# Transformer blocks with Nyström attention, windowed attention and mixture-of-experts layers

A Trainium2 kernel in raw Bass, and a series of changes to it. Each change is traced through the code, then its result is given.

The kernel keeps the residual `x` in SBUF and runs six sublayers over it: `ffn0`, `attn0`, `ffn0`, `ffn1`, `attn1`, `ffn1`. Each sublayer starts with `layernorm_T`, which normalises `x` and leaves its transpose in `xnT`; the expert layers then stream weights through two `wbuf` buffers, while `attn0` builds landmark kernels and applies a Newton iteration for the pseudo-inverse. `skew` traces the stages of successive items as a software pipeline over the eight PSUM banks, and `loop` wraps the expert and Newton loops. All order between engines is written by hand: `mark` attaches a semaphore increment to an instruction, `need` makes an engine wait for a count, and `chained` does both on one engine.

## The inputs

The reference program's inputs, by name, type and shape:

~~~text
L0_attn_x: float32 [4, 512, 128]
L0_attn_w_qkv: float32 [128, 384]
L0_attn_w_proj: float32 [128, 128]
L0_ffn_Wg: float32 [8, 128, 128]
L0_ffn_Wu: float32 [8, 128, 128]
L0_ffn_Wd: float32 [8, 128, 128]
L0_ffn_Wr: float32 [128, 8]
L0_ffn_temperature: float32 [1]
L1_attn_Wq: float32 [128, 128]
L1_attn_bq: float32 [128]
L1_attn_Wk: float32 [128, 128]
L1_attn_bk: float32 [128]
L1_attn_Wv: float32 [128, 128]
L1_attn_bv: float32 [128]
L1_attn_Wo: float32 [128, 128]
L1_attn_bo: float32 [128]
L1_ffn_router_w: float32 [32, 128]
L1_ffn_router_bias: float32 [32]
L1_ffn_gate_w: float32 [32, 128, 128]
L1_ffn_up_w: float32 [32, 128, 128]
L1_ffn_down_w: float32 [32, 128, 128]
L1_ffn_sgate_w: float32 [512, 128]
L1_ffn_sup_w: float32 [512, 128]
L1_ffn_sdown_w: float32 [128, 512]
~~~

## The kernel

This version passes the check below.

~~~python
import math
from contextlib import ExitStack, contextmanager
import numpy as np
import concourse.bass as bass
from concourse import mybir
F32 = mybir.dt.float32
U32 = mybir.dt.uint32
ALU = mybir.AluOpType
ACT = mybir.ActivationFunctionType
AX = mybir.AxisListType.X
P = 128
class Track:
    def __init__(self, sem, step=1):
        self.sem, self.step = sem, step
        self.base, self.local, self.per_iter, self.i = 0, 0, None, None
    def now(self):
        if self.i is None:
            return self.sem, self.base + self.local
        return self.sem, self.i * self.per_iter + (self.base + self.local)
    def mark(self, instruction):
        instruction.then_inc(self.sem, self.step)
        self.local += self.step
        return self.now()
def need(engine, *values):
    for sem, value in values:
        if sem is not None and not (isinstance(value, int) and value <= 0):
            engine.wait_ge(sem, value)
def skew(n, *stages):
    for t in range(n + len(stages) - 1):
        for k, stage in enumerate(stages):
            if 0 <= t - k < n:
                stage(t - k)
@contextmanager
def loop(nc, count, marks):
    with nc.Fori(0, count) as i:
        for t, n in marks.items():
            t.base, t.local, t.per_iter, t.i = t.base + t.local, 0, n * t.step, i
        yield i
        wrong = {t.sem.name: t.local // t.step for t, n in marks.items() if t.local != n * t.step}
        assert not wrong, f"marks per iteration: {wrong}"
        for t in marks:
            t.base, t.local, t.i = t.base + count * t.per_iter, 0, None
def build(nc, a, out):
    B, S, D = a["x"].shape
    T = B * S
    NT = T // P
    TB = S // P
    GW = 4 * P
    NG = T // GW
    PE, DVE, SCL, POOL, SP = nc.tensor, nc.vector, nc.scalar, nc.gpsimd, nc.sync
    with ExitStack() as ctx:
        tracks = {}
        def sb(name, shape, dt=F32):
            return ctx.enter_context(nc.sbuf_tensor(name, shape, dt))
        def track(name, step=1):
            if name not in tracks:
                tracks[name] = Track(ctx.enter_context(nc.semaphore(name)), step)
            return tracks[name]
        for name in LOOP_TRACKS:
            t = track(name, 16 if "load" in name else 1)
            SP.sem_inc(t.sem, t.step)
            t.local = t.step
        nc.all_engine_barrier()
        bank = [ctx.enter_context(nc.psum_tensor(f"bank{n}", [P, 512], F32)) for n in range(8)]
        x = sb("x", [P, NT, D])
        xn = sb("xn", [P, NT, D])
        xnT = sb("xnT", [P, T])
        ident = sb("ident", [P, P])
        ident2 = sb("ident2", [P, 64])
        headmask = sb("headmask", [P, 16])
        blockones = sb("blockones", [P, P])
        iota_e = sb("iota_e", [P, 32])
        stats = sb("stats", [P, NT, 6])
        mv = sb("mv", [P, NT, 2])
        rstd = sb("rstd", [P, NT])
        s_x = track("x_loaded", 16)
        s_w = track("small_loaded", 16)
        s_c = track("const_pool")
        s_cv = track("const_dve")
        xr = a["x"].rearrange("b (t p) d -> p (b t) d", p=P)
        s_x.mark(SP.dma_start(x[:, :, :], xr))
        def load(name, shape, src):
            t = sb(name, shape)
            s_w.mark(SCL.dma_start(t[:], src))
            return t
        Wr0 = load("Wr0", [D, 8], a["Wr"])
        temp = load("temp", [P, 1], a["temp"].rearrange("(o a) -> o a", o=1).broadcast_to([P, 1]))
        wqkv = load("wqkv", [D, 3 * D], a["wqkv"])
        wproj = load("wproj", [D, D], a["wproj"])
        Wr1 = load("Wr1", [D, 32], a["WrT"])
        rbias = load("rbias", [P, 32], a["rbias"].rearrange("(o a) -> o a", o=1).broadcast_to([P, 32]))
        wq1, wk1, wv1, wo1 = (load(n, [D, D], a[n]) for n in ("Wq", "Wk", "Wv", "Wo"))
        bq1, bk1 = (load(n, [D, 1], a[n].rearrange("(d o) -> d o", o=1)) for n in ("bq", "bk"))
        bv1, bo1 = (load(n, [P, D], a[n].rearrange("(o d) -> o d", o=1).broadcast_to([P, D])) for n in ("bv", "bo"))
        s_c.mark(POOL.memset(ident[:, :], 0.0))
        s_c.mark(POOL.memset(ident2[:, :], 0.0))
        s_c.mark(POOL.memset(headmask[:, :], 1.0))
        s_c.mark(POOL.iota(iota_e[:, :], pattern=[[1, 32]], base=0, channel_multiplier=0,
                           allow_small_or_imprecise_dtypes=True))
        need(POOL, s_c.now())
        s_c.mark(POOL.affine_select(out=ident[:, :], in_=ident[:, :], compare_op=ALU.not_equal, fill=1.0,
                                    base=0, pattern=[[-1, P]], channel_multiplier=1))
        for base in (0, -64):
            s_c.mark(POOL.affine_select(out=ident2[:, :], in_=ident2[:, :], compare_op=ALU.not_equal, fill=1.0,
                                        base=base, pattern=[[-1, 64]], channel_multiplier=1))
            need(POOL, s_c.now())
        s_c.mark(POOL.affine_select(out=headmask[:, :], in_=headmask[:, :], compare_op=ALU.is_ge, fill=0.0,
                                    base=0, pattern=[[-8, 16]], channel_multiplier=1))
        need(POOL, s_c.now())
        s_c.mark(POOL.affine_select(out=headmask[:, :], in_=headmask[:, :], compare_op=ALU.is_ge, fill=0.0,
                                    base=7, pattern=[[8, 16]], channel_multiplier=-1))
        mhalf = sb("mhalf", [P, NT])
        s_c.mark(POOL.memset(mhalf[:, :], -0.5))
        s_cv.mark(DVE.memset(blockones[0:64, 0:64], 1.0))
        s_cv.mark(DVE.memset(blockones[0:64, 64:P], 0.0))
        s_cv.mark(DVE.memset(blockones[64:P, 0:64], 0.0))
        s_cv.mark(DVE.memset(blockones[64:P, 64:P], 1.0))
        need(DVE, s_w.now())
        s_cv.mark(DVE.reciprocal(temp[:, 0:1], temp[:, 0:1]))
        for e in (PE, SCL, DVE):
            need(e, s_c.now(), s_cv.now(), s_w.now(), s_x.now())
        need(POOL, s_cv.now(), s_w.now(), s_x.now())
        s_res = track("x_updated")
        s_ln = {n: track(f"ln_{n}") for n in ("stats", "pow", "norm", "transposed", "evacuated")}
        def layernorm_T(updated, banks=(bank[6], bank[7])):
            done, pow_at = [None] * NG, [None] * NG
            def statistics(g):
                ts = range(4 * g, 4 * g + 4)
                need(DVE, updated[g])
                for t in ts:
                    v = s_ln["stats"].mark(DVE.bn_stats(out=stats[:, t, :], in_=x[:, t, :]))
                need(DVE, v)
                for t in ts:
                    v = s_ln["stats"].mark(DVE.bn_aggr(out=mv[:, t, :], in_=stats[:, t, :]))
                need(DVE, v)
                r = rstd[:, 4 * g:4 * g + 4]
                need(POOL, s_ln["stats"].mark(DVE.tensor_scalar(r, mv[:, 4 * g:4 * g + 4, 1], 1e-5, None, ALU.add)))
                pow_at[g] = s_ln["pow"].mark(POOL.tensor_tensor(r, r, mhalf[:, 4 * g:4 * g + 4], ALU.pow))
            def normalise(g):
                need(DVE, pow_at[g])
                if g == 0:
                    need(DVE, s_ln["transposed"].now())
                for t in range(4 * g, 4 * g + 4):
                    v = s_ln["norm"].mark(DVE.tensor_scalar(xn[:, t, :], x[:, t, :], mv[:, t, 0:1], rstd[:, t:t + 1],
                                                            ALU.subtract, ALU.mult))
                b = banks[g % 2]
                need(PE, v, updated[g], done[g - 2] if g > 1 else (None, 0))
                for t in range(4 * g, 4 * g + 4):
                    last = PE.transpose(b[:, t % 4 * P:(t % 4 + 1) * P], xn[:, t, :], ident[:, :])
                need(SCL, s_ln["transposed"].mark(last))
                done[g] = s_ln["evacuated"].mark(SCL.copy(xnT[:, g * GW:(g + 1) * GW], b[:, :]))
            skew(NG, statistics, normalise)
            return done
        wbuf = [sb(f"wbuf{p}", [P, 3, P]) for p in range(2)]
        sg = [sb(f"sg{p}", [P, GW]) for p in range(2)]
        hT = [sb(f"hT{p}", [P, GW]) for p in range(2)]
        wtab = sb("wtab", [P, NT, 36])
        def expert_loop(E, weights, tag, ready):
            ld = [track(f"expert_load{p}", 16) for p in range(2)]
            gate, up, down = track("expert_gate"), track("expert_up"), track("expert_down")
            silu, hid, acc = track("expert_silu"), track("expert_hidden"), s_res
            psG, psU, psO = bank[0:2], bank[2:4], bank[4:6]
            def load(e, p):
                need(SP, down.now())
                ld[p].mark(SP.dma_start(wbuf[p][:, :, :], weights[bass.ds(e, 1), :, :, :]
                                        .rearrange("o p k n -> p (o k) n")))
            def gate_up(p, g, q, gate_free, up_free, hid_loaded):
                cols = slice(g * GW, (g + 1) * GW)
                need(PE, gate_free, hid_loaded)
                gate.mark(PE.matmul(psG[q][:, :], wbuf[p][:, 0, :], xnT[:, cols], start=True, stop=True))
                need(PE, up_free)
                up.mark(PE.matmul(psU[q][:, :], wbuf[p][:, 1, :], xnT[:, cols], start=True, stop=True))
            def finish(e, p, g, q, gate_at, up_at, sg_free, hT_free, acc_before):
                need(SCL, gate_at, sg_free)
                s = silu.mark(SCL.activation(sg[q][:, :], psG[q][:, :], ACT.Silu))
                need(DVE, s, up_at, hT_free)
                h = hid.mark(DVE.tensor_tensor(hT[q][:, :], sg[q][:, :], psU[q][:, :], ALU.mult))
                need(PE, h, acc_before)
                for j in range(4):
                    last = PE.matmul(psO[q][:, j * P:(j + 1) * P], hT[q][:, j * P:(j + 1) * P],
                                     wbuf[p][:, 2, :], start=True, stop=True)
                d = down.mark(last)
                return d
            def add(e, g, q, d):
                need(DVE, d)
                for j in range(4):
                    t = 4 * g + j
                    last = DVE.scalar_tensor_tensor(out=x[:, t, :], in0=psO[q][:, j * P:(j + 1) * P],
                                                    scalar=wtab[:, t, bass.ds(e, 1)], in1=x[:, t, :],
                                                    op0=ALU.mult, op1=ALU.add)
                return acc.mark(last)
            load(0, 0)
            load(1, 1)
            need(PE, ready)
            need(DVE, *([ready]))
            gate_up(0, 0, 0, (None, 0), (None, 0), ld[0].now())
            def body(i, last_pair):
                G = [gate.now()]
                U = [up.now()]
                SI, HI, AC = [silu.now()], [hid.now()], [acc.now()]
                DN = [down.now()]
                loaded1 = ld[1].now()
                for s in range(8):
                    p, g, q = s // 4, s % 4, s % 2
                    e = i * 2 + p
                    last_step = last_pair and s == 7
                    if not last_step:
                        n = s + 1
                        if n == 4:
                            hl = loaded1
                        elif n == 8:
                            hl = ld[0].now()
                        else:
                            hl = (None, 0)
                        gate_up(0 if n in range(4) or n == 8 else 1, n % 4, n % 2, SI[-1], HI[-1], hl)
                        G.append(gate.now())
                        U.append(up.now())
                    d = finish(e, p, g, q, G[s], U[s], HI[-2] if len(HI) > 1 else HI[0],
                               DN[-2] if len(DN) > 1 else DN[0], AC[-2] if len(AC) > 1 else AC[0])
                    SI.append(silu.now())
                    HI.append(hid.now())
                    DN.append(d)
                    AC.append(add(e, g, q, d))
                    if s in (3, 7) and not last_pair:
                        load(i * 2 + 2 + p, p)
                return AC[-NG:]
            with loop(nc, E // 2 - 1, {gate: 8, up: 8, down: 8, silu: 8, hid: 8, acc: 8, ld[0]: 1, ld[1]: 1}) as i:
                body(i, False)
            return body(E // 2 - 1, True)
        r = {n: sb(f"r_{n}", [P, NT, 32]) for n in ("a", "b", "c", "d")}
        top = sb("top", [P, NT, 8])
        topi = sb("topi", [P, NT, 8], U32)
        topf = sb("topf", [P, NT, 8])
        red = {n: sb(f"red_{n}", [P, NT]) for n in ("a", "b", "c", "d")}
        def chained(tr, engine, instruction):
            v = tr.mark(instruction)
            need(engine, v)
            return v
        def logits(W, E, xT_at, tag):
            pe = track("route_logits")
            need(PE, *xT_at)
            for t in range(NT):
                last = PE.matmul(bank[2][:, t * E:(t + 1) * E], xnT[:, t * P:(t + 1) * P], W[:, :],
                                 start=True, stop=True)
            return pe.mark(last)
        def bcast(ap2, n):
            return ap2.unsqueeze(2).broadcast_to([P, NT, n])
        def top_mask(tr, scores, E, k, mask, tmp):
            for t in range(NT):
                v = tr.mark(DVE.max(out=top[:, t, :], in_=scores[:, t, 0:E]))
            need(DVE, v)
            for t in range(NT):
                v = tr.mark(DVE.max_index(out=topi[:, t, :], in_max=top[:, t, :], in_values=scores[:, t, 0:E]))
            need(DVE, v)
            chained(tr, DVE, DVE.tensor_copy(topf[:, :, :], topi[:, :, :]))
            io = iota_e[:, 0:E].unsqueeze(1).broadcast_to([P, NT, E])
            for n in range(k):
                dst = mask if n == 0 else tmp
                chained(tr, DVE, DVE.tensor_tensor(dst[:, :, 0:E], io, bcast(topf[:, :, n], E), ALU.is_equal))
                if n:
                    chained(tr, DVE, DVE.tensor_tensor(mask[:, :, 0:E], mask[:, :, 0:E], tmp[:, :, 0:E], ALU.add))
        def ffn0(tag, updated):
            E = 8
            CENTER, LOWER, UPPER = 1.0 / math.e, 0.5 - math.log(4.0 / 3.0), 0.5
            xT = layernorm_T(updated)
            dv, ac = track(f"route_dve"), track(f"route_act")
            lg = logits(Wr0, E, xT, tag)
            z, inh, w, fb = (r[n][:, :, 0:E] for n in "abcd")
            ps = bank[2][:, 0:NT * E].rearrange("p (t e) -> p t e", e=E)
            need(DVE, lg)
            v = dv.mark(DVE.tensor_scalar(z, ps, temp[:, 0:1], None, ALU.mult))
            need(SCL, v)
            v = ac.mark(SCL.activation(z, z, ACT.Exp, scale=-1.0))
            need(DVE, v)
            c = lambda ins: chained(dv, DVE, ins)
            c(DVE.tensor_scalar(z, z, 1.0, None, ALU.add))
            c(DVE.reciprocal(inh, z))
            c(DVE.tensor_scalar(z, inh, CENTER, None, ALU.subtract))
            c(DVE.tensor_scalar(w, z, -1.0, None, ALU.mult))
            v = c(DVE.tensor_tensor(z, z, w, ALU.max))
            need(SCL, v)
            ac.mark(SCL.activation(w, z, ACT.Exp, scale=-10.0))
            v = ac.mark(SCL.activation(fb, z, ACT.Exp, scale=-1.0 / 0.3))
            need(DVE, v)
            c(DVE.tensor_scalar(z, inh, LOWER, None, ALU.is_ge))
            c(DVE.tensor_tensor(w, w, z, ALU.mult))
            c(DVE.tensor_scalar(z, inh, UPPER, None, ALU.is_le))
            c(DVE.tensor_tensor(w, w, z, ALU.mult))
            c(DVE.tensor_reduce(out=red["a"][:, :], in_=w, axis=AX, op=ALU.add))
            c(DVE.tensor_scalar(red["a"][:, :], red["a"][:, :], 1e-8, None, ALU.is_lt))
            c(DVE.tensor_scalar(red["b"][:, :], red["a"][:, :], -1.0, 1.0, ALU.mult, ALU.add))
            top_mask(dv, r["d"], E, 2, r["a"], r["b"])
            c(DVE.tensor_tensor(fb, fb, z, ALU.mult))
            c(DVE.tensor_reduce(out=red["c"][:, :], in_=fb, axis=AX, op=ALU.add))
            c(DVE.tensor_scalar(red["c"][:, :], red["c"][:, :], 1e-8, None, ALU.max))
            c(DVE.reciprocal(red["c"][:, :], red["c"][:, :]))
            c(DVE.tensor_tensor(red["c"][:, :], red["c"][:, :], red["a"][:, :], ALU.mult))
            c(DVE.tensor_tensor(fb, fb, bcast(red["c"][:, :], E), ALU.mult))
            c(DVE.tensor_tensor(w, w, bcast(red["b"][:, :], E), ALU.mult))
            c(DVE.tensor_tensor(w, w, fb, ALU.add))
            c(DVE.tensor_reduce(out=red["c"][:, :], in_=w, axis=AX, op=ALU.add))
            c(DVE.tensor_scalar(red["c"][:, :], red["c"][:, :], 1e-8, None, ALU.max))
            c(DVE.reciprocal(red["c"][:, :], red["c"][:, :]))
            c(DVE.tensor_scalar(red["c"][:, :], red["c"][:, :], 0.5, None, ALU.mult))
            v = c(DVE.tensor_tensor(wtab[:, :, 0:E], w, bcast(red["c"][:, :], E), ALU.mult))
            return expert_loop(E, a["ffn0_w"], tag, v)
        def ffn1(tag, updated):
            E = 32
            xT = layernorm_T(updated)
            dv, ac = track(f"route_dve"), track(f"route_act")
            lg = logits(Wr1, E, xT, tag)
            z, w, sc = (r[n][:, :, :] for n in "abd")
            ps = bank[2][:, 0:NT * E].rearrange("p (t e) -> p t e", e=E)
            need(DVE, lg)
            c = lambda ins: chained(dv, DVE, ins)
            c(DVE.tensor_tensor(z, ps, rbias[:, :].unsqueeze(1).broadcast_to([P, NT, E]), ALU.add))
            c(DVE.tensor_reduce(out=red["a"][:, :], in_=z, axis=AX, op=ALU.max))
            v = c(DVE.tensor_tensor(z, z, bcast(red["a"][:, :], E), ALU.subtract))
            need(SCL, v)
            v = ac.mark(SCL.activation(z, z, ACT.Exp))
            need(DVE, v)
            c(DVE.tensor_reduce(out=red["a"][:, :], in_=z, axis=AX, op=ALU.add))
            c(DVE.reciprocal(red["a"][:, :], red["a"][:, :]))
            c(DVE.tensor_tensor(sc, z, bcast(red["a"][:, :], E), ALU.mult))
            top_mask(dv, r["d"], E, 4, r["a"], r["b"])
            c(DVE.tensor_tensor(sc, sc, z, ALU.mult))
            c(DVE.tensor_reduce(out=red["a"][:, :], in_=sc, axis=AX, op=ALU.add))
            c(DVE.tensor_scalar(red["a"][:, :], red["a"][:, :], 1e-12, None, ALU.max))
            c(DVE.reciprocal(red["a"][:, :], red["a"][:, :]))
            c(DVE.tensor_scalar(red["a"][:, :], red["a"][:, :], 0.5, None, ALU.mult))
            c(DVE.tensor_tensor(wtab[:, :, 0:E], sc, bcast(red["a"][:, :], E), ALU.mult))
            v = c(DVE.memset(wtab[:, :, E:E + 4], 0.5))
            return expert_loop(E + 4, a["ffn1_w"], tag, v)
        H, HD, M = 16, 8, 64
        NK = H // 2
        R = S // M
        qT, kT = sb("qT", [P, T]), sb("kT", [P, T])
        v_sb = sb("v_sb", [P, NT, D])
        klm, qlm = sb("klm", [P, B, M]), sb("qlm", [P, B, M])
        QB, KB = sb("QB", [P, B, H * M]), sb("KB", [P, B, H * M])
        m1 = [sb(f"m1_{p}", [P, NK]) for p in range(2)]
        r1 = sb("r1", [P, NK, 2])
        E3, E3T = sg, hT
        m3, s3 = sb("m3", [P, B, NK]), sb("s3", [P, B, NK])
        m2, s2, rden = sb("m2", [P, NK]), sb("s2", [P, NK]), sb("rden", [P, B, NK])
        Kc = [sb(f"Kc{b}", [P, NK, M]) for b in range(2)]
        KTbd, KTc = sb("KTbd", [P, NK, P]), sb("KTc", [P, NK, M])
        Kbd, Abd, Pbd = ([sb(f"{n}{b}", [P, NK, P]) for b in range(B)] for n in ("Kbd", "Abd", "Pbd"))
        E1 = [Abd[2 + p][:, :, :].rearrange("p k m -> p (k m)") for p in range(2)]
        E1T = [Pbd[p] for p in range(2)]
        Tc = [sb(f"Tc{b}", [P, NK, M]) for b in range(B)]
        Ac = sb("Ac", [P, NK, M])
        y = sb("y", [P, B, NK, HD])
        WC = 2 * HD + 2
        WB = sb("WB", [P, B, NK, WC])
        sv = [sb(f"sv{p}", [P, D]) for p in range(2)]
        svT = [sb(f"svT{p}", [P, D]) for p in range(2)]
        I7, I15, I13 = sb("I7", [P, M]), sb("I15", [P, M]), sb("I13", [P, M])
        pe, dv, ac, po = track("attn_pe"), track("attn_dve"), track("attn_act"), track("attn_pool")
        newton = [{n: track(f"newton{b}_{n}") for n in ("pe", "dve", "act", "y")} for b in range(B)]
        def V(ins):
            return chained(dv, DVE, ins)
        def m8(ap2):
            return ap2.unsqueeze(2).broadcast_to([P, NK, M])
        def pv(b):
            return b[:, :].rearrange("p (k m) -> p k m", m=M)
        def pairs(ap2):
            return ap2.unsqueeze(1).broadcast_to([P, NK, M])
        def attn0_constants():
            for b in range(B):
                for t in (Kbd[b], Abd[b], Pbd[b]):
                    chained(po, POOL, POOL.memset(t[:, :, :], 0.0))
            chained(po, POOL, POOL.memset(WB[:, :, :, :], 0.0))
            need(POOL, po.now())
            chained(po, POOL, POOL.memset(WB[0:64, :, :, 2 * HD:2 * HD + 1], 1.0))
            v = chained(po, POOL, POOL.memset(WB[64:P, :, :, 2 * HD + 1:WC], 1.0))
            for t, f in ((I7, 7.0), (I15, 15.0), (I13, 3.25)):
                dv.mark(DVE.tensor_scalar(t[:, :], ident2[:, :], f, None, ALU.mult))
            need(DVE, dv.now(), v)
            need(SCL, dv.now(), v)
            need(PE, dv.now(), v)
        def attn0(updated):
            xT = layernorm_T(updated)
            for e in (DVE, SCL, PE, POOL):
                need(e, updated[-1])
            q_at, k_at, v_at, QB_at, KB_at, klm_at, proj = ([None] * B for _ in range(7))
            free = {}
            def project(b):
                cols = slice(b * S, (b + 1) * S)
                bq, bk, bv = bank[3 * (b % 2)], bank[3 * (b % 2) + 1], bank[3 * (b % 2) + 2]
                need(PE, xT[b], *free.get(b - 2, ()))
                pq = pe.mark(PE.matmul(bq[:, :], wqkv[:, 0:D], xnT[:, cols], start=True, stop=True))
                pk = pe.mark(PE.matmul(bk[:, :], wqkv[:, D:2 * D], xnT[:, cols], start=True, stop=True))
                for j in range(TB):
                    t = b * TB + j
                    last = PE.matmul(bv[:, j * P:(j + 1) * P], xnT[:, t * P:(t + 1) * P], wqkv[:, 2 * D:3 * D],
                                     start=True, stop=True)
                pvv = pe.mark(last)
                need(SCL, pq)
                q_at[b] = ac.mark(SCL.mul(qT[:, cols], bq[:, :], HD ** -0.5))
                need(DVE, pk)
                k_at[b] = dv.mark(DVE.tensor_copy(kT[:, cols], bk[:, :]))
                need(SCL, pvv)
                v_at[b] = ac.mark(SCL.copy(v_sb[:, b * TB:(b + 1) * TB, :], bv[:, :].rearrange("p (j d) -> p j d", d=D)))
                free[b] = (q_at[b], k_at[b], v_at[b])
            def landmarks(b):
                cols = slice(b * S, (b + 1) * S)
                need(DVE, q_at[b], k_at[b])
                for src, lm in ((qT, qlm), (kT, klm)):
                    dv.mark(DVE.tensor_reduce(out=lm[:, b, :], in_=src[:, cols].rearrange("p (m r) -> p m r", r=R), axis=AX, op=ALU.add))
                need(DVE, dv.now())
                for lm in (qlm, klm):
                    klm_at[b] = dv.mark(DVE.tensor_scalar(lm[:, b, :], lm[:, b, :], 1.0 / R, None, ALU.mult))
                need(DVE, dv.now())
                need(POOL, dv.now())
                hm = headmask[:, :].unsqueeze(2).broadcast_to([P, H, M])
                for eng, tr, lm, dst, at in ((DVE, dv, qlm, QB, QB_at), (POOL, po, klm, KB, KB_at)):
                    at[b] = chained(tr, eng, eng.tensor_tensor(dst[:, b, :].rearrange("p (h m) -> p h m", m=M),
                                                      lm[:, b, :].unsqueeze(1).broadcast_to([P, H, M]), hm, ALU.mult))
            skew(B, project, landmarks)
            Qp = lambda b, k: QB[:, b, k * 2 * M:(k + 1) * 2 * M]
            e3_at, e3T_free, s_free, t_free, sc_at, tr_at, kv_done = {}, {}, {}, {}, {}, {}, {}
            bankK, bank2 = bank[4], bank[5]
            fronts = (q_at[-1], k_at[-1], v_at[-1])
            def scores3(i):
                b, k = divmod(i, NK)
                need(PE, QB_at[b], k_at[b], s_free.get(i - 2, fronts[0]), fronts[1], fronts[2])
                sc_at[i] = pe.mark(PE.matmul(bank[i % 2][:, :], Qp(b, k), kT[:, b * S:(b + 1) * S], start=True, stop=True))
                need(DVE, sc_at[i])
                v = dv.mark(DVE.tensor_reduce(out=m3[:, b, k:k + 1], in_=bank[i % 2][:, :], axis=AX, op=ALU.max, negate=True))
                need(SCL, v, tr_at.get(i - 2, (None, 0)))
                e3_at[i] = s_free[i] = ac.mark(SCL.activation(E3[i % 2][:, :], bank[i % 2][:, :], ACT.Exp,
                                                              bias=m3[:, b, k:k + 1], accum_out=s3[:, b, k:k + 1]))
            def transpose3(i):
                b, k = divmod(i, NK)
                bt = bank[2 + i % 2]
                need(PE, e3_at[i], t_free.get(i - 2, (None, 0)))
                for j in range(TB):
                    last = PE.transpose(bt[:, j * P:(j + 1) * P], E3[i % 2][:, j * P:(j + 1) * P], ident[:, :])
                tr_at[i] = pe.mark(last)
                eng, tr = ((SCL, ac), (DVE, dv))[i % 2]
                need(eng, tr_at[i], kv_done.get(i - 2, (None, 0)))
                cp = SCL.copy(E3T[i % 2][:, :], bt[:, :]) if eng is SCL else DVE.tensor_copy(E3T[i % 2][:, :], bt[:, :])
                t_free[i] = tr.mark(cp)
            def values3(i):
                b, k = divmod(i, NK)
                need(PE, t_free[i])
                for j in range(TB):
                    last = PE.matmul(bankK[:, (b * NK + k) * 16:(b * NK + k + 1) * 16], E3T[i % 2][:, j * P:(j + 1) * P],
                                     v_sb[:, b * TB + j, k * 16:(k + 1) * 16], start=(j == 0), stop=(j == TB - 1))
                kv_done[i] = pe.mark(last)
            k2 = {}
            def kernel2(i):
                b, step = divmod(i, NK)
                kc = Kc[b % 2]
                if step == 0:
                    need(PE, k2.get("free2", fronts[2]), klm_at[b])
                    for k in range(NK):
                        last = PE.matmul(bank2[:, k * M:(k + 1) * M], Qp(b, k), klm[:, b, :], start=True, stop=True)
                    need(DVE, pe.mark(last), k2.get("bd", (None, 0)))
                    V(DVE.tensor_reduce(out=m2[:, :], in_=pv(bank2), axis=AX, op=ALU.max))
                    k2["sub"] = dv.mark(DVE.tensor_tensor(kc[:, :, :], pv(bank2), m8(m2[:, :]), ALU.subtract))
                elif step == 1:
                    need(SCL, k2["sub"])
                    k2["exp"] = ac.mark(SCL.activation(kc[:, :, :], kc[:, :, :], ACT.Exp))
                elif step == 2:
                    need(DVE, k2["exp"])
                    V(DVE.tensor_reduce(out=s2[:, :], in_=kc[:, :, :], axis=AX, op=ALU.add))
                    V(DVE.reciprocal(s2[:, :], s2[:, :]))
                    k2["K"] = dv.mark(DVE.tensor_tensor(kc[:, :, :], kc[:, :, :], m8(s2[:, :]), ALU.mult))
                    need(POOL, k2["K"])
                    chained(po, POOL, POOL.tensor_copy(Kbd[b][0:64, :, 0:M], kc[0:64]))
                    k2["bd"] = chained(po, POOL, POOL.tensor_copy(Kbd[b][64:P, :, M:P], kc[64:P]))
                elif step == 4:
                    need(PE, k2["K"], k2["bd"], k2["sub"], k2.get("ktfree", (None, 0)))
                    k2["sum"] = pe.mark(PE.matmul(bank2[:, :], blockones[:, :], kc[:, :, :], start=True, stop=True))
                    for k in range(NK):
                        last = PE.transpose(bank[6 + k // 4][:, k % 4 * P:(k % 4 + 1) * P], Kbd[b][:, k, :], ident[:, :])
                    k2["kt"] = pe.mark(last)
                    need(DVE, k2["sum"])
                    V(DVE.tensor_reduce(out=rden[:, b, :], in_=pv(bank2), axis=AX, op=ALU.max))
                    k2["rden"] = V(DVE.reciprocal(rden[:, b, :], rden[:, b, :]))
                    need(SCL, k2["kt"], k2.get("afree", (None, 0)))
                    for h in range(2):
                        k2["ktbd"] = k2["ktfree"] = ac.mark(SCL.copy(KTbd[:, 4 * h:4 * h + 4, :],
                                                                     bank[6 + h][:, :].rearrange("p (k m) -> p k m", m=P)))
                elif step == 5:
                    need(POOL, k2["ktbd"])
                    chained(po, POOL, POOL.tensor_copy(KTc[0:64, :, :], KTbd[0:64, :, 0:M]))
                    k2["ktc"] = chained(po, POOL, POOL.tensor_copy(KTc[64:P, :, :], KTbd[64:P, :, M:P]))
                elif step == 7:
                    need(PE, k2["ktc"], k2["rden"])
                    for k in range(NK):
                        last = PE.matmul(bank2[:, k * M:(k + 1) * M], KTbd[:, k, :], KTc[:, k, :], start=True, stop=True)
                    k2["afree"] = pe.mark(last)
                    need(DVE, k2["afree"], k2.get("Abd", (None, 0)))
                    k2["free2"] = V(DVE.tensor_tensor(Ac[:, :, :], pv(bank2), m8(rden[:, b, :]), ALU.mult))
                    need(POOL, k2["free2"])
                    chained(po, POOL, POOL.tensor_copy(Abd[b][0:64, :, 0:M], Ac[0:64]))
                    k2["Abd"] = chained(po, POOL, POOL.tensor_copy(Abd[b][64:P, :, M:P], Ac[64:P]))
                    V(DVE.scalar_tensor_tensor(out=Tc[b][:, :, :], in0=Ac[:, :, :], scalar=-1.0, in1=pairs(I7[:, :]),
                                               op0=ALU.mult, op1=ALU.add))
            skew(B * NK, scores3, transpose3, values3, kernel2)
            need(DVE, kv_done[B * NK - 1], ac.now())
            V(DVE.reciprocal(s3[:, :, :], s3[:, :, :]))
            kv = bankK[:, :].rearrange("p (g d) -> p g d", d=2 * HD)
            for h in range(2):
                rows = slice(64 * h, 64 * h + 64)
                y_at = V(DVE.tensor_tensor(y[rows, :, :, :].rearrange("p b k d -> p (b k) d"), kv[rows, :, HD * h:HD * h + HD],
                                           s3[rows, :, :].rearrange("p b k -> p (b k)").unsqueeze(2).broadcast_to([64, B * NK, HD]), ALU.mult))
            need(PE, y_at, k2["Abd"], dv.now())
            need(SCL, y_at, k2["Abd"])
            need(DVE, k2["Abd"])
            def newton_step(last_step):
                pe_ = [n["pe"] for n in newton]
                for b in range(B):
                    n = newton[b]
                    need(PE, n["dve"].now(), n["act"].now())
                for c, diag in ((-1.0, I15), (-0.25, I13)):
                    for b in range(B):
                        n = newton[b]
                        need(PE, n["dve"].now())
                        for k in range(NK):
                            last = PE.matmul(bank[b][:, k * M:(k + 1) * M], Abd[b][:, k, :], Tc[b][:, k, :], start=True, stop=True)
                        need(DVE, n["pe"].mark(last))
                        n["dve"].mark(DVE.scalar_tensor_tensor(out=Tc[b][:, :, :], in0=pv(bank[b]), scalar=c, in1=pairs(diag[:, :]),
                                                               op0=ALU.mult, op1=ALU.add))
                        if diag is I13:
                            need(SCL, n["dve"].now(), n["y"].now())
                            SCL.copy(Pbd[b][0:64, :, 0:M], Tc[b][0:64])
                            n["act"].mark(SCL.copy(Pbd[b][64:P, :, M:P], Tc[b][64:P]))
                for b in range(B):
                    n = newton[b]
                    if not last_step:
                        need(PE, n["dve"].now())
                        for k in range(NK):
                            last = PE.matmul(bank[b][:, k * M:(k + 1) * M], Abd[b][:, k, :], Tc[b][:, k, :], start=True, stop=True)
                        at = n["pe"].mark(last)
                        need(DVE, at, n["act"].now())
                        n["dve"].mark(DVE.scalar_tensor_tensor(out=Tc[b][:, :, :], in0=pv(bank[b]), scalar=-1.0, in1=pairs(I7[:, :]),
                                                               op0=ALU.mult, op1=ALU.add))
                    need(PE, n["act"].now())
                    for k in range(NK):
                        last = PE.matmul(bank[4 + b][:, k * HD:(k + 1) * HD], Pbd[b][:, k, :], y[:, b, k, :], start=True, stop=True)
                    n["y"].mark(last)
                    need(SCL, n["y"].now())
                    ymark = SCL.copy(y[:, b, :, :], bank[4 + b][:, 0:NK * HD].rearrange("p (k d) -> p k d", d=HD))
                    if not last_step:
                        need(SCL, n["dve"].now())
                        SCL.copy(Abd[b][0:64, :, 0:M], pv(bank[b])[0:64])
                        n["act"].mark(SCL.copy(Abd[b][64:P, :, M:P], pv(bank[b])[64:P]))
                    else:
                        n["act"].mark(ymark)
            marks = {t: c for n in newton for t, c in ((n["pe"], 3), (n["dve"], 3), (n["act"], 2), (n["y"], 1))}
            with loop(nc, 5, marks):
                newton_step(False)
            newton_step(True)
            for b in range(B):
                need(PE, newton[b]["act"].now())
                for k in range(NK):
                    last = PE.matmul(bank[4 + b][:, k * HD:(k + 1) * HD], Kbd[b][:, k, :], y[:, b, k, :], start=True, stop=True)
                need(DVE, pe.mark(last))
                kv = bank[4 + b][:, 0:NK * HD].rearrange("p (k d) -> p k d", d=HD)
                for h in range(2):
                    rows = slice(64 * h, 64 * h + 64)
                    WB_at = dv.mark(DVE.tensor_tensor(WB[rows, b, :, HD * h:HD * h + HD], kv[rows, :, :],
                                                      rden[rows, b, :].unsqueeze(2).broadcast_to([64, NK, HD]), ALU.mult))
            need(PE, dv.now(), *(n["dve"].now() for n in newton))
            e1_at, h_free, c_done, t1_free, sv_done, sv_free, svT_done, svT_ev, pr_done = ({} for _ in range(9))
            def scores1(t):
                b, j = divmod(t, TB)
                need(PE, KB_at[b], q_at[b])
                for h in range(2):
                    i = 2 * t + h
                    need(PE, h_free.get(i - 3, (None, 0)))
                    at = pe.mark(PE.matmul(bank[i % 3][:, :], qT[:, t * P:(t + 1) * P], KB[:, b, h * 512:(h + 1) * 512], start=True, stop=True))
                    need(DVE, at, c_done.get(t - 2, (None, 0)))
                    V(DVE.tensor_reduce(out=m1[h][:, :], in_=pv(bank[i % 3]), axis=AX, op=ALU.max))
                    h_free[i] = dv.mark(DVE.tensor_tensor(E1[t % 2][:, h * 512:(h + 1) * 512].rearrange("p (k m) -> p k m", m=M),
                                                          pv(bank[i % 3]), m8(m1[h][:, :]), ALU.subtract))
                    need(SCL, h_free[i])
                    e1_at[t] = ac.mark(SCL.activation(E1[t % 2][:, h * 512:(h + 1) * 512], E1[t % 2][:, h * 512:(h + 1) * 512], ACT.Exp))
            def transpose1(t):
                need(PE, e1_at[t])
                for h in range(2):
                    need(PE, t1_free.get((t - 1, h), (None, 0)))
                    for k in range(4):
                        last = PE.transpose(bank[3 + h][:, k * P:(k + 1) * P], E1[t % 2][:, (4 * h + k) * P:(4 * h + k + 1) * P], ident[:, :])
                    c_done[t] = pe.mark(last)
                    need(SCL, c_done[t], sv_done.get(t - 2, (None, 0)))
                    t1_free[t, h] = ac.mark(SCL.copy(E1T[t % 2][:, 4 * h:4 * h + 4, :], bank[3 + h][:, :].rearrange("p (k t) -> p k t", t=P)))
            def values1(t):
                b = t // TB
                need(PE, t1_free[t, 1], sv_free.get(t - 1, (None, 0)))
                for k in range(NK):
                    last = PE.matmul(bank[5][:, k * WC:(k + 1) * WC], E1T[t % 2][:, k, :], WB[:, b, k, :], start=True, stop=True)
                sv_done[t] = pe.mark(last)
                o = bank[5][:, 0:NK * WC].rearrange("p (k c) -> p k c", c=WC)
                need(DVE, sv_done[t], svT_done.get(t - 2, (None, 0)))
                V(DVE.reciprocal(r1[:, :, :], o[:, :, 2 * HD:WC]))
                sv_free[t] = dv.mark(DVE.tensor_tensor(sv[t % 2][:, :].rearrange("p (k h d) -> p k h d", h=2, d=HD),
                                                       o[:, :, 0:2 * HD].rearrange("p k (h d) -> p k h d", d=HD),
                                                       r1[:, :, :].unsqueeze(3).broadcast_to([P, NK, 2, HD]), ALU.mult))
            def transpose_sv(t):
                need(PE, sv_free[t], svT_ev.get(t - 1, (None, 0)))
                svT_done[t] = pe.mark(PE.transpose(bank[6][:, 0:P], sv[t % 2][:, :], ident[:, :]))
                need(SCL, svT_done[t], pr_done.get(t - 2, (None, 0)))
                svT_ev[t] = ac.mark(SCL.copy(svT[t % 2][:, :], bank[6][:, 0:P]))
            res = {}
            def output(t):
                need(PE, svT_ev[t], res.get(t - 1, (None, 0)))
                pr_done[t] = pe.mark(PE.matmul(bank[7][:, 0:D], svT[t % 2][:, :], wproj[:, :], start=True, stop=True))
                need(DVE, pr_done[t])
                res[t] = s_res.mark(DVE.tensor_tensor(x[:, t, :], bank[7][:, 0:D], x[:, t, :], ALU.add))
            skew(NT, scores1, transpose1, values1, transpose_sv, output)
            return [res[TB * b + TB - 1] for b in range(B)]
        NW = 2 * S // P - 1
        Ew = [sb(f"Ew{p}", [P, P]) for p in range(3)]
        EwT = [sb(f"EwT{p}", [P, P]) for p in range(2)]
        mw, sw = sb("mw", [P, B * NW]), sb("sw", [P, B * NW])
        bqs = sb("bqs", [P, 1])
        oT = [sb(f"oT{p}", [P, S]) for p in range(2)]
        ORDER = [w for w in range(0, NW, 2)] + [w for w in range(1, NW, 2)]
        def attn1(updated):
            SC = 1.0 / math.sqrt(8.0)
            xT = layernorm_T(updated)
            for e in (DVE, SCL, PE, POOL):
                need(e, updated[-1])
            vw = QB
            V(DVE.tensor_scalar(bqs[:, :], bq1[:, :], SC, None, ALU.mult))
            need(SCL, dv.now())
            q_at, k_at, v_at = ([None] * B for _ in range(3))
            def project(b):
                cols = slice(b * S, (b + 1) * S)
                need(PE, xT[b])
                if b:
                    need(PE, q_at[b - 1], k_at[b - 1])
                pq = pe.mark(PE.matmul(bank[0][:, :], wq1[:, :], xnT[:, cols], start=True, stop=True))
                pk = pe.mark(PE.matmul(bank[1][:, :], wk1[:, :], xnT[:, cols], start=True, stop=True))
                need(SCL, pq)
                q_at[b] = ac.mark(SCL.activation(qT[:, cols], bank[0][:, :], ACT.Identity, bias=bqs[:, 0:1], scale=SC))
                need(SCL, pk)
                k_at[b] = ac.mark(SCL.activation(kT[:, cols], bank[1][:, :], ACT.Identity, bias=bk1[:, 0:1]))
                for g, n in ((0, 4), (1, NW - 4)):
                    bk = bank[2 + 2 * (b % 2) + g]
                    if b > 1:
                        need(PE, v_at[b - 2])
                    for w in range(n):
                        c = b * S + (4 * g + w) * 64
                        last = PE.matmul(bk[:, w * P:(w + 1) * P], xnT[:, c:c + P], wv1[:, :], start=True, stop=True)
                    need(DVE, pe.mark(last))
                    v_at[b] = dv.mark(DVE.tensor_tensor(vw[:, b, 4 * g * D:(4 * g + n) * D].rearrange("p (w d) -> p w d", d=D),
                                                        bk[:, 0:n * P].rearrange("p (w d) -> p w d", d=D),
                                                        bv1[:, :].unsqueeze(1).broadcast_to([P, n, D]), ALU.add))
            for b in range(B):
                project(b)
            need(PE, dv.now(), ac.now())
            s_at, n_at, t_at, c_at, o_at, res = ({} for _ in range(6))
            def scores(i):
                b, n = divmod(i, NW)
                w = ORDER[n]
                win = slice(b * S + w * 64, b * S + w * 64 + P)
                bs, e = bank[i % 2], Ew[i % 3]
                need(PE, s_at.get(i - 2, (None, 0)))
                need(DVE, pe.mark(PE.matmul(bs[:, 0:P], qT[:, win], kT[:, win], start=True, stop=True)))
                v = dv.mark(DVE.tensor_reduce(out=mw[:, i:i + 1], in_=bs[:, 0:P], axis=AX, op=ALU.max, negate=True))
                need(SCL, v, t_at.get(i - 3, (None, 0)))
                s_at[i] = ac.mark(SCL.activation(e[:, :], bs[:, 0:P], ACT.Exp, bias=mw[:, i:i + 1], accum_out=sw[:, i:i + 1]))
            def normalise(i):
                e = Ew[i % 3]
                need(DVE, s_at[i])
                V(DVE.reciprocal(sw[:, i:i + 1], sw[:, i:i + 1]))
                n_at[i] = dv.mark(DVE.tensor_scalar(e[:, :], e[:, :], sw[:, i:i + 1], None, ALU.mult))
            def transposed(i):
                need(PE, n_at[i], c_at.get(i - 2, (None, 0)))
                t_at[i] = pe.mark(PE.transpose(bank[2 + i % 2][:, 0:P], Ew[i % 3][:, :], ident[:, :]))
                need(SCL, t_at[i], o_at.get(i - 2, (None, 0)))
                c_at[i] = ac.mark(SCL.copy(EwT[i % 2][:, :], bank[2 + i % 2][:, 0:P]))
            ev = {}
            def values(i):
                b, n = divmod(i, NW)
                w = ORDER[n]
                bo = bank[4 + b % 2]
                need(PE, c_at[i], ev.get(b - 2, (None, 0)))
                o_at[i] = pe.mark(PE.matmul(bo[:, w * 64:w * 64 + P], vw[:, b, w * D:(w + 1) * D], EwT[i % 2][:, :],
                                            start=(n == 0), stop=(n == NW - 1), skip_group_check=True))
                if n == NW - 1:
                    need(SCL, o_at[i], res.get(b - 2, (None, 0)))
                    o = oT[b % 2]
                    SCL.copy(o[:, 0:64], bo[:, 0:64])
                    SCL.mul(o[:, 64:S - 64], bo[:, 64:S - 64], 0.5)
                    ev[b] = ac.mark(SCL.copy(o[:, S - 64:S], bo[:, S - 64:S]))
            def output(i):
                b, n = divmod(i, NW)
                if n != NW - 1:
                    return
                bo = bank[6 + b % 2]
                need(PE, ev[b], res.get(b - 2, (None, 0)))
                for j in range(TB):
                    last = PE.matmul(bo[:, j * P:(j + 1) * P], oT[b % 2][:, j * P:(j + 1) * P], wo1[:, :], start=True, stop=True)
                need(DVE, pe.mark(last))
                xs = x[:, b * TB:(b + 1) * TB, :]
                V(DVE.tensor_tensor(xs, bo[:, :].rearrange("p (j d) -> p j d", d=D), xs, ALU.add))
                res[b] = s_res.mark(DVE.tensor_tensor(xs, xs, bo1[:, :].unsqueeze(1).broadcast_to([P, TB, D]), ALU.add))
            skew(B * NW, scores, normalise, transposed, values, output)
            return [res[b] for b in range(B)]
        attn0_constants()
        up = [s_x.now()] * NG
        up = ffn0("f0a", up)
        up = attn0(up)
        up = ffn0("f0b", up)
        up = ffn1("f1a", up)
        up = attn1(up)
        up = ffn1("f1b", up)
        s_out = track("stored", 16)
        need(SP, s_res.now())
        s_out.mark(SP.dma_start(out.rearrange("b (t p) d -> p (b t) d", p=P), x[:, :, :]))
        need(SP, s_out.now())
LOOP_TRACKS = ("expert_load0 expert_load1 expert_gate expert_up expert_down expert_silu expert_hidden x_updated "
               + " ".join(f"newton{b}_{n}" for b in range(4) for n in ("pe", "dve", "act", "y"))).split()
_X = "x wqkv wproj Wr temp WrT rbias Wq Wk Wv Wo bq bk bv bo ffn0_w ffn1_w".split()
def kernel(**inputs):
    import numpy as _np
    import concourse.bacc as _bacc
    from concourse import mybir as _mybir
    from concourse.bass_utils import run_bass_kernel_spmd as _run
    i = {k: _np.asarray(v) for k, v in inputs.items()}
    t = lambda w: w.transpose(0, 2, 1)
    rows = lambda w: w.reshape(4, P, w.shape[1])
    g0, u0, d0 = (i[f"L0_ffn_{n}"] for n in ("Wg", "Wu", "Wd"))
    g1 = _np.concatenate([t(i["L1_ffn_gate_w"]), t(rows(i["L1_ffn_sgate_w"]))])
    u1 = _np.concatenate([t(i["L1_ffn_up_w"]), t(rows(i["L1_ffn_sup_w"]))])
    d1 = _np.concatenate([t(i["L1_ffn_down_w"]), i["L1_ffn_sdown_w"].T.reshape(4, P, P)])
    a = {
        "x": i["L0_attn_x"], "wqkv": i["L0_attn_w_qkv"], "wproj": i["L0_attn_w_proj"],
        "Wr": i["L0_ffn_Wr"], "temp": i["L0_ffn_temperature"],
        "WrT": i["L1_ffn_router_w"].T, "rbias": i["L1_ffn_router_bias"],
        "Wq": i["L1_attn_Wq"], "Wk": i["L1_attn_Wk"], "Wv": i["L1_attn_Wv"], "Wo": i["L1_attn_Wo"],
        "bq": i["L1_attn_bq"], "bk": i["L1_attn_bk"], "bv": i["L1_attn_bv"], "bo": i["L1_attn_bo"],
        "ffn0_w": _np.stack([g0, u0, d0], axis=2),
        "ffn1_w": _np.stack([g1, u1, d1], axis=2),
    }
    nc = _bacc.Bacc("TRN2", target_bir_lowering=False, num_devices=1)
    arrays, aps = {}, {}
    for name in _X:
        v = _np.ascontiguousarray(a[name])
        arrays[f"in_{name}"] = v
        aps[name] = nc.dram_tensor(f"in_{name}", v.shape, _mybir.dt.from_np(v.dtype), kind="ExternalInput").ap()
    out = nc.dram_tensor("out", a["x"].shape, _mybir.dt.float32, kind="ExternalOutput").ap()
    build(nc, aps, out)
    return _run(nc, [arrays], core_ids=[0]).results[0]["out"]
~~~

## The check

Each version is built for the chip and then run in the instruction-level simulator with its race detector on. The run must end, and the outputs must be finite and agree with the reference within bounds. A version can fail by a data race (a PSUM bank conflict among them), a semaphore race, a deadlock, NaN or inf, wrong values, a read of memory that it has not written, or a refusal by the build. The simulator fills memory that was never written with NaN and refuses most reads of bytes that still belong to an earlier tile.

## Change 1, to the kernel above

~~~diff
--- before.py
+++ after.py
@@ -369,11 +369,11 @@
         def attn0_constants():
             for b in range(B):
                 for t in (Kbd[b], Abd[b], Pbd[b]):
-                    chained(po, POOL, POOL.memset(t[:, :, :], 0.0))
-            chained(po, POOL, POOL.memset(WB[:, :, :, :], 0.0))
+                    po.mark(POOL.memset(t[:, :, :], 0.0))
+            po.mark(POOL.memset(WB[:, :, :, :], 0.0))
             need(POOL, po.now())
-            chained(po, POOL, POOL.memset(WB[0:64, :, :, 2 * HD:2 * HD + 1], 1.0))
-            v = chained(po, POOL, POOL.memset(WB[64:P, :, :, 2 * HD + 1:WC], 1.0))
+            po.mark(POOL.memset(WB[0:64, :, :, 2 * HD:2 * HD + 1], 1.0))
+            v = po.mark(POOL.memset(WB[64:P, :, :, 2 * HD + 1:WC], 1.0))
             for t, f in ((I7, 7.0), (I15, 15.0), (I13, 3.25)):
                 dv.mark(DVE.tensor_scalar(t[:, :], ident2[:, :], f, None, ALU.mult))
             need(DVE, dv.now(), v)
~~~

The change drops the POOL wait after each memset in `attn0_constants`, leaving only the semaphore marks and the single `need(POOL, po.now())` between the zero and one fills of `WB`. Two things are to be checked: whether that wait covers the zero fill of `WB` before the one fills overlap it, and whether `v` covers every memset of `Kbd`, `Abd`, `Pbd` and `WB` for the engines that wait on it.

The loop marks `attn_pool` once for each of the 4 × 3 fills of `Kbd`, `Abd` and `Pbd`, and the zero fill of `WB` is the 13th mark. The track is not in `LOOP_TRACKS`, so it starts at 0, and `need(POOL, po.now())` waits for 13, which takes all 13 completions. Both one fills stand behind that wait. They write column 16 of rows 0 to 63 and column 17 of rows 64 to 127, which are disjoint.

`v` is 15, the number of all marks so far. DVE, SCL and PE each wait for it, so every fill has landed for them.

POOL itself remains: by the Trainium skill's "GPSIMD Engine Reference", consecutive Pool instructions are no barrier between Q7 cores. An instruction starting at row 64 gives rows 64 to 79 to core 0, a full-height one to core 4. The wait for 13 separates the fill of `WB[64:P` from the full-height fills. POOL's next instruction, `ALU.pow` in `statistics`, waits for an `ln_stats` mark that DVE makes after its wait on `v`.

Verdict: it passes the check.

Result: the version passed the check.

## Change 2, to the kernel above

~~~diff
--- before.py
+++ after.py
@@ -486,8 +486,8 @@
                                                                      bank[6 + h][:, :].rearrange("p (k m) -> p k m", m=P)))
                 elif step == 5:
                     need(POOL, k2["ktbd"])
-                    chained(po, POOL, POOL.tensor_copy(KTc[0:64, :, :], KTbd[0:64, :, 0:M]))
-                    k2["ktc"] = chained(po, POOL, POOL.tensor_copy(KTc[64:P, :, :], KTbd[64:P, :, M:P]))
+                    po.mark(POOL.tensor_copy(KTc[0:64, :, :], KTbd[0:64, :, 0:M]))
+                    k2["ktc"] = po.mark(POOL.tensor_copy(KTc[64:P, :, :], KTbd[64:P, :, M:P]))
                 elif step == 7:
                     need(PE, k2["ktc"], k2["rden"])
                     for k in range(NK):
@@ -496,8 +496,8 @@
                     need(DVE, k2["afree"], k2.get("Abd", (None, 0)))
                     k2["free2"] = V(DVE.tensor_tensor(Ac[:, :, :], pv(bank2), m8(rden[:, b, :]), ALU.mult))
                     need(POOL, k2["free2"])
-                    chained(po, POOL, POOL.tensor_copy(Abd[b][0:64, :, 0:M], Ac[0:64]))
-                    k2["Abd"] = chained(po, POOL, POOL.tensor_copy(Abd[b][64:P, :, M:P], Ac[64:P]))
+                    po.mark(POOL.tensor_copy(Abd[b][0:64, :, 0:M], Ac[0:64]))
+                    k2["Abd"] = po.mark(POOL.tensor_copy(Abd[b][64:P, :, M:P], Ac[64:P]))
                     V(DVE.scalar_tensor_tensor(out=Tc[b][:, :, :], in0=Ac[:, :, :], scalar=-1.0, in1=pairs(I7[:, :]),
                                                op0=ALU.mult, op1=ALU.add))
             skew(B * NK, scores3, transpose3, values3, kernel2)
~~~

The change replaces `chained` by `po.mark` for the POOL copies into `KTc` and `Abd[b]` in `kernel2`, so POOL no longer waits after each of them. Two things are to be checked: whether PE's wait on `k2["ktc"]` covers both halves of `KTc`, and whether waits on `k2["Abd"]` cover both copies before `Ac` is rewritten or `Abd[b]` is read.

Before `kernel2`, `attn_pool` has 19 marks: 15 from `attn0_constants` and 4 from the `KB` products. Each batch adds six, so the `KTc` copies of batch b are marks 22 + 6b and 23 + 6b, and `k2["ktc"]` holds the second. PE waits for it at step 7. POOL's next copies wait for `k2["free2"]`, which follows PE's matmuls of that step, so no later mark can stand in for a missing half.

`k2["Abd"]` is 25 + 6b. At step 7 of the next batch DVE waits for it before writing `Ac`, and also for `k2["afree"]`, behind which PE has waited for 29 + 6b. After the skew PE, SCL and DVE wait for 43, the total, before `Abd` is used.

On POOL, cores 0 to 3 serve every half-height copy, for rows 0 to 63 and for rows 64 to 127 alike, so no two cores meet on the same rows. The full-height `KB` products before them are waited for through `chained`, and the next full-height `ALU.pow` follows DVE's wait for 43.

Verdict: it passes the check.

Result: the version passed the check.

## Change 3, on top of change 2

~~~diff
--- before.py
+++ after.py
@@ -469,8 +469,8 @@
                     V(DVE.reciprocal(s2[:, :], s2[:, :]))
                     k2["K"] = dv.mark(DVE.tensor_tensor(kc[:, :, :], kc[:, :, :], m8(s2[:, :]), ALU.mult))
                     need(POOL, k2["K"])
-                    chained(po, POOL, POOL.tensor_copy(Kbd[b][0:64, :, 0:M], kc[0:64]))
-                    k2["bd"] = chained(po, POOL, POOL.tensor_copy(Kbd[b][64:P, :, M:P], kc[64:P]))
+                    po.mark(POOL.tensor_copy(Kbd[b][0:64, :, 0:M], kc[0:64]))
+                    k2["bd"] = po.mark(POOL.tensor_copy(Kbd[b][64:P, :, M:P], kc[64:P]))
                 elif step == 4:
                     need(PE, k2["K"], k2["bd"], k2["sub"], k2.get("ktfree", (None, 0)))
                     k2["sum"] = pe.mark(PE.matmul(bank2[:, :], blockones[:, :], kc[:, :, :], start=True, stop=True))
@@ -496,8 +496,8 @@
                     need(DVE, k2["afree"], k2.get("Abd", (None, 0)))
                     k2["free2"] = V(DVE.tensor_tensor(Ac[:, :, :], pv(bank2), m8(rden[:, b, :]), ALU.mult))
                     need(POOL, k2["free2"])
-                    po.mark(POOL.tensor_copy(Abd[b][0:64, :, 0:M], Ac[0:64]))
-                    k2["Abd"] = po.mark(POOL.tensor_copy(Abd[b][64:P, :, M:P], Ac[64:P]))
+                    chained(po, POOL, POOL.tensor_copy(Abd[b][0:64, :, 0:M], Ac[0:64]))
+                    k2["Abd"] = chained(po, POOL, POOL.tensor_copy(Abd[b][64:P, :, M:P], Ac[64:P]))
                     V(DVE.scalar_tensor_tensor(out=Tc[b][:, :, :], in0=Ac[:, :, :], scalar=-1.0, in1=pairs(I7[:, :]),
                                                op0=ALU.mult, op1=ALU.add))
             skew(B * NK, scores3, transpose3, values3, kernel2)
~~~

The change drops POOL's waits after the two copies into `Kbd[b]` in `kernel2` and restores them after the two copies into `Abd[b]`. Two things are to be checked: whether PE's wait on `k2["bd"]` covers both halves of `Kbd[b]` before the transposes, and whether both copies have finished reading `kc` before DVE rewrites that `Kc` buffer.

`attn_pool` stands at 19 marks before `kernel2`, and each batch adds six. The two `Kbd[b]` copies are marks 20 + 6b and 21 + 6b, and `k2["bd"]` holds the second. At step 4 PE waits for `k2["bd"]` before the transposes of `Kbd[b]`. POOL's next copies, into `KTc`, wait for `k2["ktbd"]`, SCL's copy of those transposes, so the count 21 + 6b consists of all marks made so far and both halves are in place.

The buffer `Kc[b % 2]` is written again at step 0 of batch b + 2. At step 4 of batch b DVE waits for `k2["sum"]`, a matmul that PE issues behind its wait for `k2["bd"]`. Everything DVE issues after that follows both reads of `kc`.

On POOL, a copy starting at row 64 gives rows 64 to 79 to core 0, while a full-height instruction gives them to core 4. `chained` in `landmarks` makes POOL wait for all 19 earlier marks before the first `Kbd` copy. The half-height copies then share one core mapping, and the restored wait after `Abd[3]` reaches 43 before the next `ALU.pow`.

Verdict: it passes the check.

Result: the version passed the check.

## Change 4, on top of change 1

~~~diff
--- before.py
+++ after.py
@@ -338,16 +338,17 @@
         v_sb = sb("v_sb", [P, NT, D])
         klm, qlm = sb("klm", [P, B, M]), sb("qlm", [P, B, M])
         QB, KB = sb("QB", [P, B, H * M]), sb("KB", [P, B, H * M])
+        E1 = [sb(f"E1_{p}", [P, H * M]) for p in range(2)]
+        E1T = [sb(f"E1T_{p}", [P, NK, P]) for p in range(2)]
         m1 = [sb(f"m1_{p}", [P, NK]) for p in range(2)]
         r1 = sb("r1", [P, NK, 2])
-        E3, E3T = sg, hT
+        E3 = [sb(f"E3_{p}", [P, S]) for p in range(2)]
+        E3T = [sb(f"E3T_{p}", [P, S]) for p in range(2)]
         m3, s3 = sb("m3", [P, B, NK]), sb("s3", [P, B, NK])
         m2, s2, rden = sb("m2", [P, NK]), sb("s2", [P, NK]), sb("rden", [P, B, NK])
         Kc = [sb(f"Kc{b}", [P, NK, M]) for b in range(2)]
         KTbd, KTc = sb("KTbd", [P, NK, P]), sb("KTc", [P, NK, M])
         Kbd, Abd, Pbd = ([sb(f"{n}{b}", [P, NK, P]) for b in range(B)] for n in ("Kbd", "Abd", "Pbd"))
-        E1 = [Abd[2 + p][:, :, :].rearrange("p k m -> p (k m)") for p in range(2)]
-        E1T = [Pbd[p] for p in range(2)]
         Tc = [sb(f"Tc{b}", [P, NK, M]) for b in range(B)]
         Ac = sb("Ac", [P, NK, M])
         y = sb("y", [P, B, NK, HD])
@@ -415,7 +416,7 @@
                 need(POOL, dv.now())
                 hm = headmask[:, :].unsqueeze(2).broadcast_to([P, H, M])
                 for eng, tr, lm, dst, at in ((DVE, dv, qlm, QB, QB_at), (POOL, po, klm, KB, KB_at)):
-                    at[b] = chained(tr, eng, eng.tensor_tensor(dst[:, b, :].rearrange("p (h m) -> p h m", m=M),
+                    at[b] = tr.mark(eng.tensor_tensor(dst[:, b, :].rearrange("p (h m) -> p h m", m=M),
                                                       lm[:, b, :].unsqueeze(1).broadcast_to([P, H, M]), hm, ALU.mult))
             skew(B, project, landmarks)
             Qp = lambda b, k: QB[:, b, k * 2 * M:(k + 1) * 2 * M]
@@ -469,8 +470,8 @@
                     V(DVE.reciprocal(s2[:, :], s2[:, :]))
                     k2["K"] = dv.mark(DVE.tensor_tensor(kc[:, :, :], kc[:, :, :], m8(s2[:, :]), ALU.mult))
                     need(POOL, k2["K"])
-                    chained(po, POOL, POOL.tensor_copy(Kbd[b][0:64, :, 0:M], kc[0:64]))
-                    k2["bd"] = chained(po, POOL, POOL.tensor_copy(Kbd[b][64:P, :, M:P], kc[64:P]))
+                    po.mark(POOL.tensor_copy(Kbd[b][0:64, :, 0:M], kc[0:64]))
+                    k2["bd"] = po.mark(POOL.tensor_copy(Kbd[b][64:P, :, M:P], kc[64:P]))
                 elif step == 4:
                     need(PE, k2["K"], k2["bd"], k2["sub"], k2.get("ktfree", (None, 0)))
                     k2["sum"] = pe.mark(PE.matmul(bank2[:, :], blockones[:, :], kc[:, :, :], start=True, stop=True))
@@ -486,8 +487,8 @@
                                                                      bank[6 + h][:, :].rearrange("p (k m) -> p k m", m=P)))
                 elif step == 5:
                     need(POOL, k2["ktbd"])
-                    chained(po, POOL, POOL.tensor_copy(KTc[0:64, :, :], KTbd[0:64, :, 0:M]))
-                    k2["ktc"] = chained(po, POOL, POOL.tensor_copy(KTc[64:P, :, :], KTbd[64:P, :, M:P]))
+                    po.mark(POOL.tensor_copy(KTc[0:64, :, :], KTbd[0:64, :, 0:M]))
+                    k2["ktc"] = po.mark(POOL.tensor_copy(KTc[64:P, :, :], KTbd[64:P, :, M:P]))
                 elif step == 7:
                     need(PE, k2["ktc"], k2["rden"])
                     for k in range(NK):
@@ -496,8 +497,8 @@
                     need(DVE, k2["afree"], k2.get("Abd", (None, 0)))
                     k2["free2"] = V(DVE.tensor_tensor(Ac[:, :, :], pv(bank2), m8(rden[:, b, :]), ALU.mult))
                     need(POOL, k2["free2"])
-                    chained(po, POOL, POOL.tensor_copy(Abd[b][0:64, :, 0:M], Ac[0:64]))
-                    k2["Abd"] = chained(po, POOL, POOL.tensor_copy(Abd[b][64:P, :, M:P], Ac[64:P]))
+                    po.mark(POOL.tensor_copy(Abd[b][0:64, :, 0:M], Ac[0:64]))
+                    k2["Abd"] = po.mark(POOL.tensor_copy(Abd[b][64:P, :, M:P], Ac[64:P]))
                     V(DVE.scalar_tensor_tensor(out=Tc[b][:, :, :], in0=Ac[:, :, :], scalar=-1.0, in1=pairs(I7[:, :]),
                                                op0=ALU.mult, op1=ALU.add))
             skew(B * NK, scores3, transpose3, values3, kernel2)
@@ -536,7 +537,7 @@
                         for k in range(NK):
                             last = PE.matmul(bank[b][:, k * M:(k + 1) * M], Abd[b][:, k, :], Tc[b][:, k, :], start=True, stop=True)
                         at = n["pe"].mark(last)
-                        need(DVE, at, n["act"].now())
+                        need(DVE, at)
                         n["dve"].mark(DVE.scalar_tensor_tensor(out=Tc[b][:, :, :], in0=pv(bank[b]), scalar=-1.0, in1=pairs(I7[:, :]),
                                                                op0=ALU.mult, op1=ALU.add))
                     need(PE, n["act"].now())
@@ -615,7 +616,7 @@
             skew(NT, scores1, transpose1, values1, transpose_sv, output)
             return [res[TB * b + TB - 1] for b in range(B)]
         NW = 2 * S // P - 1
-        Ew = [sb(f"Ew{p}", [P, P]) for p in range(3)]
+        Ew = [sb(f"Ew{p}", [P, P]) for p in range(2)]
         EwT = [sb(f"EwT{p}", [P, P]) for p in range(2)]
         mw, sw = sb("mw", [P, B * NW]), sb("sw", [P, B * NW])
         bqs = sb("bqs", [P, 1])
@@ -660,20 +661,20 @@
                 b, n = divmod(i, NW)
                 w = ORDER[n]
                 win = slice(b * S + w * 64, b * S + w * 64 + P)
-                bs, e = bank[i % 2], Ew[i % 3]
+                bs, e = bank[i % 2], Ew[i % 2]
                 need(PE, s_at.get(i - 2, (None, 0)))
                 need(DVE, pe.mark(PE.matmul(bs[:, 0:P], qT[:, win], kT[:, win], start=True, stop=True)))
                 v = dv.mark(DVE.tensor_reduce(out=mw[:, i:i + 1], in_=bs[:, 0:P], axis=AX, op=ALU.max, negate=True))
-                need(SCL, v, t_at.get(i - 3, (None, 0)))
+                need(SCL, v, t_at.get(i - 2, (None, 0)))
                 s_at[i] = ac.mark(SCL.activation(e[:, :], bs[:, 0:P], ACT.Exp, bias=mw[:, i:i + 1], accum_out=sw[:, i:i + 1]))
             def normalise(i):
-                e = Ew[i % 3]
+                e = Ew[i % 2]
                 need(DVE, s_at[i])
                 V(DVE.reciprocal(sw[:, i:i + 1], sw[:, i:i + 1]))
                 n_at[i] = dv.mark(DVE.tensor_scalar(e[:, :], e[:, :], sw[:, i:i + 1], None, ALU.mult))
             def transposed(i):
                 need(PE, n_at[i], c_at.get(i - 2, (None, 0)))
-                t_at[i] = pe.mark(PE.transpose(bank[2 + i % 2][:, 0:P], Ew[i % 3][:, :], ident[:, :]))
+                t_at[i] = pe.mark(PE.transpose(bank[2 + i % 2][:, 0:P], Ew[i % 2][:, :], ident[:, :]))
                 need(SCL, t_at[i], o_at.get(i - 2, (None, 0)))
                 c_at[i] = ac.mark(SCL.copy(EwT[i % 2][:, :], bank[2 + i % 2][:, 0:P]))
             ev = {}
~~~

The change gives `E1`, `E1T`, `E3` and `E3T` their own buffers, drops several waits, including DVE's on `n["act"]`, and rotates `Ew` over two buffers. Two things are to be checked: whether the added buffers fit in SBUF beside the rest, and whether the writes that reuse `Tc[b]` and `Ew[i % 2]` come after the last reads of their old contents.

The code works with S = 512, B = 4, D = 128. By the Trainium skill's "SBUF — State Buffer", a partition has 224 KiB less 16 KiB of descriptor scratch: about 208 KiB. Without padding, `x` through `red` take 55,660 and `qT` through `KB` 59,392. `E1` and `E1T` now take 8,192 each, `E3` and `E3T` 4,096 each: 24,576 where aliases took nothing. The small statistics add 576, `Kc`, `KTbd` and `KTc` 10,240, the twelve `Kbd`, `Abd`, `Pbd` tensors 49,152, and `Tc`, `Ac`, `y` 11,264. The sum is 210,860. That leaves about 2,000 bytes, and `WB` asks for 4 × 8 × 18 × 4 = 2,304.

The reuses are unordered as well. DVE's third write of `Tc[b]` waits only for `at`, a PE mark, while SCL can still be copying `Tc[b]` into `Pbd[b]`. `skew` traces `scores(i)` before `transposed(i - 2)`, so `t_at.get(i - 2, (None, 0))` yields no wait before `Ew[i % 2]` is overwritten. Neither is met first: the build stops while allocating `WB`, before `attn0` emits any instruction.

Verdict: the build refuses it.

Result: the version was refused by the build.

~~~text
AssertionError: ran out of SBUF while allocating tensor WB (dt.float32[128, 4, 8, 18]); need 2304B, have 1888B (base=227456, top=229344)
  line 751, in kernel: build(nc, aps, out)
  line 356, in build: WB = sb("WB", [P, B, NK, WC])
  line 54, in sb: return ctx.enter_context(nc.sbuf_tensor(name, shape, dt))
~~~

## Change 5, on top of change 3

~~~diff
--- before.py
+++ after.py
@@ -415,7 +415,7 @@
                 need(POOL, dv.now())
                 hm = headmask[:, :].unsqueeze(2).broadcast_to([P, H, M])
                 for eng, tr, lm, dst, at in ((DVE, dv, qlm, QB, QB_at), (POOL, po, klm, KB, KB_at)):
-                    at[b] = chained(tr, eng, eng.tensor_tensor(dst[:, b, :].rearrange("p (h m) -> p h m", m=M),
+                    at[b] = tr.mark(eng.tensor_tensor(dst[:, b, :].rearrange("p (h m) -> p h m", m=M),
                                                       lm[:, b, :].unsqueeze(1).broadcast_to([P, H, M]), hm, ALU.mult))
             skew(B, project, landmarks)
             Qp = lambda b, k: QB[:, b, k * 2 * M:(k + 1) * 2 * M]
@@ -486,8 +486,8 @@
                                                                      bank[6 + h][:, :].rearrange("p (k m) -> p k m", m=P)))
                 elif step == 5:
                     need(POOL, k2["ktbd"])
-                    po.mark(POOL.tensor_copy(KTc[0:64, :, :], KTbd[0:64, :, 0:M]))
-                    k2["ktc"] = po.mark(POOL.tensor_copy(KTc[64:P, :, :], KTbd[64:P, :, M:P]))
+                    chained(po, POOL, POOL.tensor_copy(KTc[0:64, :, :], KTbd[0:64, :, 0:M]))
+                    k2["ktc"] = chained(po, POOL, POOL.tensor_copy(KTc[64:P, :, :], KTbd[64:P, :, M:P]))
                 elif step == 7:
                     need(PE, k2["ktc"], k2["rden"])
                     for k in range(NK):
~~~

The change drops the DVE and POOL waits after the `QB` and `KB` products in `landmarks` and restores POOL's waits after the two copies into `KTc`. Two things are to be checked: whether `KB_at[b]` orders POOL's write of `KB` before `scores1` reads it, and whether the PE reads of `QB` in `scores3` and `kernel2` are ordered after DVE's write.

The `KB` products are marks 16 to 19 of `attn_pool`. `scores1` waits for `KB_at[b]`, behind PE's earlier wait for 43, so that read is ordered. `scores3` waits for `QB_at[b]`, and step 0 of `kernel2` stands three skew steps later on the same PE queue, so the `QB` reads are ordered too.

POOL against itself is not. The last product, for batch 3, reads `klm` and `headmask` over 128 rows, with core 4 on rows 64 to 79. The next POOL work is step 2 of batch 0: `need(POOL, k2["K"])` and two copies by `po.mark`. `k2["K"]` is a DVE count, and nothing behind it waited for marks 16 to 19. The copy reading `kc[64:P]` starts at row 64, so core 0 takes rows 64 to 79.

By the Trainium skill's "GPSIMD Engine Reference", a core starts its next instruction as soon as its own share is done. Core 0 can therefore read rows 64 to 79 while core 4 is still reading them. The waits restored after `KTc` come only at step 5. Two Q7 cores that read the same 16 partitions at one time can corrupt data, even when the tensors differ, so this is a race inside POOL.

Verdict: it fails with a data race.

Result: the version failed with a data race.

~~~text
RaceCondition: Serialization hazard (Pool instruction with Q7 core 4 reading SBUF partitions 64-79 then Pool instruction with Q7 core 0 reading SBUF partitions 64-79): the earlier instruction is Pool instruction #42 and engine Pool is only synchronized with Pool instructions through #38 when the current instruction issues; two Q7 cores both reading, or both writing, the same 16 SBUF partitions at the same time can corrupt data and hang the Pool engine (seen on trn2 hardware). Make the Pool engine wait for the earlier instruction's completion before it issues the current one.
Earlier instruction:
[cut]
~~~
